# A change to a kernel

A Trainium2 kernel in raw Bass. Each change is traced through the code before it is run; then its result is given, and at the end why.

## The inputs

From the reference program:

~~~python
kernel_name = 'mk_prb_d2_jaxref_r8_61ae59'
~~~

The reference program's inputs, by name, type and shape:

~~~text
L0_attn_x: float32 [4, 512, 128]
L0_attn_down_w: float32 [128, 256]
L0_attn_down_b: float32 [256]
L0_attn_up_w: float32 [256, 128]
L0_attn_up_b: float32 [128]
L0_attn_wq: float32 [256, 256]
L0_attn_wk: float32 [256, 256]
L0_attn_wv: float32 [256, 256]
L0_attn_wo: float32 [256, 256]
L0_attn_W1: float32 [2, 128, 128]
L0_attn_b1: float32 [2, 1, 128]
L0_attn_ttt_ln_w: float32 [2, 128]
L0_attn_ttt_ln_b: float32 [2, 128]
L0_attn_lr_w: float32 [2, 1, 256]
L0_attn_lr_b: float32 [2]
L0_attn_tok_idx: float32 [16]
L0_attn_post_w: float32 [256]
L0_attn_post_b: float32 [256]
L0_attn_ln_w: float32 [256]
L0_attn_ln_b: float32 [256]
L0_ffn_cn_w1: float32 [128, 128]
L0_ffn_cn_b1: float32 [128]
L0_ffn_cn_w2: float32 [128, 64]
L0_ffn_cn_b2: float32 [64]
L0_ffn_cn_w3: float32 [64, 32]
L0_ffn_cn_b3: float32 [32]
L0_ffn_cn_w4: float32 [32, 1]
L0_ffn_cn_b4: float32 [1]
L0_ffn_gc_w1: float32 [128, 64]
L0_ffn_gc_b1: float32 [64]
L0_ffn_gc_w2: float32 [64, 32]
L0_ffn_gc_b2: float32 [32]
L0_ffn_gc_w3: float32 [32, 1]
L0_ffn_gc_b3: float32 [1]
L0_ffn_adaptive_range: float32 [1]
L1_attn_W_x: float32 [256, 128]
L1_attn_b_x: float32 [256]
L1_attn_W_g: float32 [256, 128]
L1_attn_b_g: float32 [256]
L1_attn_conv_w: float32 [256, 1, 3]
L1_attn_conv_b: float32 [256]
L1_attn_A_raw: float32 [256, 16]
L1_attn_B_ssm: float32 [256, 16]
L1_attn_C_ssm: float32 [256, 16]
L1_attn_W_dt: float32 [256, 128]
L1_attn_b_dt: float32 [256]
L1_attn_W_out: float32 [128, 256]
L1_attn_b_out: float32 [128]
L1_attn_ln_g: float32 [128]
L1_attn_ln_b: float32 [128]
L1_ffn_gate_w: float32 [128, 8]
L1_ffn_w1: float32 [8, 128, 64]
L1_ffn_b1: float32 [8, 64]
L1_ffn_w2: float32 [8, 64, 128]
L1_ffn_b2: float32 [8, 128]
~~~

## The kernel

This version passes the check below. Parts that the changes do not touch are left out, as marked.

~~~python
import math
from contextlib import ExitStack
import concourse.bass as bass
import numpy as np
from concourse import mybir
F32 = mybir.dt.float32
U32 = mybir.dt.uint32
ACT = mybir.ActivationFunctionType
ALU = mybir.AluOpType
AX = mybir.AxisListType.X
P = 128
B, L, D = 4, 512, 128
TOK = B * L
NT = TOK // P
TPB = L // P
H, F, K = 2, 128, 16
HD = H * F
STEPS = L // K
# ... lines 19 to 23 left out
NCH = L // TC
# ... lines 25 to 75 left out
def build(nc, a, const, out):
    ctx = ExitStack()
    with ctx, nc.allow_non_contiguous_dma(reason="bias columns and token regrouping"):
        at, ncol = constant_columns()
        taken = set()
        def unique(name):
            while name in taken:
                name += "_"
            taken.add(name)
# ... lines 85 to 98 left out
        region1 = sb("region1", [P, 2 * B * L])
# ... lines 100 to 146 left out
def layer0_in(nc, a, const, out, g):
# ... lines 148 to 150 left out
    with ExitStack() as c:
# ... lines 152 to 188 left out
        with ExitStack() as c1:
# ... lines 190 to 222 left out
            def scan_constants(ch, dve):
# ... lines 224 to 227 left out
                ch.link(nc.vector.tensor_tensor(m0.ti[:], con("inv")[:, 0:K], m0.tok[:], ALU.add))
# ... lines 229 to 234 left out
                ch.mark(nc.vector.tensor_reduce(m0.wmean[:], m0.w0[:], AX, ALU.add))
                dve.wait_ge(biases_read, 5)
                ch.mark(nc.vector.tensor_reduce(m0.bmean[:], m0.b1r[:], AX, ALU.add))
# ... lines 238 to 242 left out
                for h in range(H):
                    ch.mark(nc.vector.tensor_scalar(m0.w0c[:, h, :], m0.w0[:, h, :], m0.wmean[:, h:h + 1], None, ALU.subtract))
                ch.link(nc.vector.tensor_scalar(m0.bias0[:], m0.b1r[:], m0.bmean[:, 0:1], None, ALU.subtract))
                dve.sem_inc(biases_read, 1)
            with nc.Block() as block:
# ... lines 248 to 297 left out
                def _(dve):
# ... lines 299 to 313 left out
                    def turned_copy(b):
                        dve.wait_ge(xnT_mm, b + 1)
                        ch.mark(nc.vector.tensor_copy(xnT[:, b * L:(b + 1) * L], bank[4 + b][:, :]))
                        turned_at.append(ch.n)
                    for b in range(B):
# ... lines 319 to 321 left out
                        for i in range(b * TPB, (b + 1) * TPB):
                            nc.vector.tensor_scalar(xn[:, i, :], xt[:, i, :], mv[:, i, 0:1], rstd[:, i:i + 1],
                                                    ALU.subtract, ALU.mult).then_inc(xn_done, 1)
# ... lines 325 to 329 left out
                    for n in range(8):
                        t, m = divmod(n, 2)
                        dve.wait_ge(sig_done, n + 1)
                        if n == 2:
                            dve.wait_ge(proj_in, loads[proj_in])
                            for h in range(H):
                                nc.vector.tensor_tensor(w4[:, :, h, F:2 * F], w4[:, :, h, 0:F],
                                                        wv[:, :, h * F:h * F + F], ALU.subtract).then_inc(w4_done, 1)
                            nc.vector.tensor_scalar(lrb[:], lrb[:], 0.5, None, ALU.mult).then_inc(biases_read, 1)
                        nc.vector.scalar_tensor_tensor(out=hT[:, m, t * 512:(t + 1) * 512], in0=bank[n % 4][:, :],
                                                       scalar=down_b[:, m:m + 1], in1=sig[:, n % 2, :],
                                                       op0=ALU.add, op1=ALU.mult).then_inc(hT_done, 1)
                    ch.link(nc.vector.tensor_reduce(mean[:], xnT[:, :].rearrange("p (b l) -> p b l", b=B), AX, ALU.add))
                    nc.vector.tensor_scalar(mean[:], mean[:], 1.0 / L, None, ALU.mult).then_inc(mean_done, 1)
# ... lines 344 to 351 left out
                    nc.vector.tensor_tensor(up_bias[:], bank[4][0:D, HD:HD + 1], upb_raw[:], ALU.add).then_inc(biases_read, 1)
# ... lines 353 to 358 left out
                    nc.vector.tensor_scalar(alpha[:], alpha[:], arange[:, 0:1], 0.1, ALU.mult, ALU.add).then_inc(coefs_done, 1)
                    for cyc in range(CYC):
                        for b in range(B):
# ... lines 362 to 372 left out
                            if cyc + 1 < CYC:
                                ins = nc.vector.tensor_tensor(xs[cyc + 1][:, cols(b)], xs[cyc][:, cols(b)], move[:, b % 2, :], ALU.add)
                            else:
                                ins = nc.vector.scalar_tensor_tensor(out=ffnT[:, cols(b)], in0=xs[cyc][:, cols(b)],
                                                                     scalar=up_bias[:, 0:1], in1=move[:, b % 2, :],
                                                                     op0=ALU.add, op1=ALU.add)
                            ins.then_inc(upd, 1)
                @block.tensor
                def _(pe):
# ... lines 382 to 430 left out
                    for n in range(8):
                        t, m = divmod(n, 2)
# ... lines 433 to 501 left out
                def _(act):
                    left = units()
                    def rows_of(i, h):
# ... lines 505 to 509 left out
                        act.activation(stage[:, i % 2, h, 3 * F:RC], src[:, 3 * F:RC], ACT.Tanh, bias=lrb[:, h:h + 1],
                                       scale=0.5).then_inc(lr_done, 1)
                    def fill():
                        rows_of(*next(left))
                    def gelu(dst, src, bias, mm, count, done):
                        act.wait_ge(mm, count)
                        act.activation(dst, src, ACT.Gelu, bias=bias).then_inc(done, 1)
# ... lines 517 to 523 left out
                    def couple(cyc, b):
# ... lines 525 to 528 left out
                        act.activation(tanh[:, b, :], wide(b)[:, :], ACT.Tanh, bias=half_b4[:], scale=0.5).then_inc(layer_act[3], 1)
# ... lines 530 to 534 left out
                        act.activation(coup[:, b, :], tanh[:, b, :], ACT.Identity, bias=alpha[:, b:b + 1],
                                       scale=beta[:, 0:1]).then_inc(coupled, 1)
# ... lines 537 to 539 left out
                    for b in range(B):
                        act.wait_ge(stats_done, b + 1)
                        s = slice(b * TPB, (b + 1) * TPB)
                        act.activation(std[:, s], mv[:, s, 1], ACT.Sqrt, bias=con("eps5")).then_inc(std_done, 1)
                    act.wait_ge(down_in, loads[down_in])
                    act.wait_ge(proj_in, loads[proj_in])
                    for n in range(8):
# ... lines 547 to 549 left out
                        act.activation(sig[:, n % 2, :], bank[n % 4][:, :], ACT.Sigmoid,
                                       bias=down_b[:, n % 2:n % 2 + 1]).then_inc(sig_done, 1)
# ... lines 552 to 568 left out
                    act.activation(gf[:], bank[6][:, 0:B], ACT.Tanh, bias=half_gb3[:], scale=0.5).then_inc(gc_act, 1)
# ... lines 570 to 589 left out
                def _(pool):
# ... lines 591 to 596 left out
                    for cyc in range(CYC):
                        for b in range(B):
# ... lines 599 to 609 left out
                            nc.gpsimd.tensor_tensor(tws[cyc + 1][:, cols(b)], tws[cyc][:, cols(b)], turn[:, b % 2, :],
                                                    ALU.subtract).then_inc(turn_done, 1)
# ... lines 612 to 622 left out
def ttt(nc, a, g):
# ... lines 624 to 630 left out
    with ExitStack() as c:
# ... lines 632 to 658 left out
        with nc.Block() as block:
# ... lines 660 to 773 left out
            def _(act):
# ... lines 775 to 786 left out
                def z_deviation(s):
                    act.wait_ge(var_done, s + 1)
                    nc.scalar.activation(std[:], mv[:, 1:2], ACT.Sqrt, bias=con("eps6")).then_inc(std_done, 1)
                def zbar_deviation(t):
                    act.wait_ge(bvar_done, t + 1)
                    nc.scalar.activation(bstd[:], bmv[:, 1:2], ACT.Sqrt, bias=con("eps6")).then_inc(bstd_done, 1)
                def scaled(s):
                    act.wait_ge(rr_done, s + 1)
                    act.wait_ge(v_order, MARKS * s + GY)
                    nc.scalar.activation(gyr[:], gy[:], ACT.Copy, scale=rr[:, 0:1]).then_inc(gyr_done, 1)
# ... lines 797 to 822 left out
            def _(pool):
                def prep(s, p):
# ... lines 825 to 829 left out
                    nc.gpsimd.tensor_tensor(cc[:, p % 2, :], gd[:], ggb[:], ALU.add).then_inc(cc_done, 1)
                    wait(pool, ob_done, s - 3)
                    nc.gpsimd.tensor_tensor(xqb[:, p, :], rows[:, p, R2:3 * F], gbr[:], ALU.add).then_inc(xqb_done, 1)
# ... lines 833 to 835 left out
                def output(t, p):
                    pool.wait_ge(brs_done, t + 1)
                    pool.sem_inc(waited, 1)
                    nc.gpsimd.tensor_scalar(xh[:], raw[:, p % 2, :], bmv[:, 0:1], brs[:, 0:1], ALU.subtract,
# ... lines 840 to 846 left out
                    nc.gpsimd.tensor_tensor(ob[:, p % 2, :], xg[:], xqb[:, p, :], ALU.add).then_inc(ob_done, 1)
# ... lines 848 to 857 left out
            def _(dve):
                def plain():
                    dve.sem_inc(waited, 1)
                def query_mask(s, p, read):
# ... lines 862 to 864 left out
                    nc.vector.scalar_tensor_tensor(out=pm[:, p % 2, :], in0=prep_bank[:, R2:R2 + P], scalar=1.0,
                                                   in1=tim[:], op0=ALU.add, op1=ALU.mult).then_inc(mask_done, 1)
                def pair_mask(s, p):
                    dve.wait_ge(gram_mm, s + 2)
                    nc.vector.scalar_tensor_tensor(out=pair[:, p % 2, :], in0=prep_bank[:, R2 + P:R2 + 2 * P],
                                                   scalar=1.0, in1=blkt[:], op0=ALU.add, op1=ALU.mult).then_inc(pair_done, 1)
# ... lines 871 to 880 left out
                def gradient(s, p, zbar, left):
# ... lines 882 to 900 left out
                    mark(nc.vector.scalar_tensor_tensor(out=pz, in0=z, scalar=mean, in1=g2[:],
                                                        op0=ALU.subtract, op1=ALU.mult))
# ... lines 903 to 906 left out
                    nc.vector.tensor_scalar(rr[:], rows[:, p, 3 * F:RC], 1.0, r[:, 0:1], ALU.add, ALU.mult).then_inc(rr_done, 1)
                    dve.wait_ge(cc_done, s + 1)
                    gys = mark(nc.vector.scalar_tensor_tensor(out=gy[:], in0=pz, scalar=r[:, 0:1], in1=cc[:, p % 2, :],
                                                              op0=ALU.mult, op1=ALU.add))
# ... lines 911 to 914 left out
                    need(mark(nc.vector.scalar_tensor_tensor(out=junk[:], in0=z, scalar=mean, in1=gy[:],
                                                             op0=ALU.subtract, op1=ALU.mult, accum_out=es[:])))
# ... lines 917 to 921 left out
                    nc.vector.scalar_tensor_tensor(out=grad[:, p % 2, :], in0=z, scalar=sc[:, 0:1], in1=gyr[:],
                                                   op0=ALU.mult, op1=ALU.subtract).then_inc(grad_done, 1)
# ... lines 924 to 934 left out
def layer0_out(nc, a, g):
# ... lines 936 to 938 left out
    with ExitStack() as c:
# ... lines 940 to 949 left out
        on = lambda n, s: 0 <= n - s < NT
        with nc.Block() as block:
# ... lines 952 to 959 left out
            def _(dve):
# ... lines 961 to 963 left out
                for n in range(TURNS):
# ... lines 965 to 971 left out
                    for part, ks in enumerate(((0, 1), (2,))):
                        ks = [k for k in ks if on(n, norms[k][0])]
                        if part and ks:
                            nc.vector.tensor_tensor(xt[:, ix, :], xt[:, ix, :], bank[5 - p][:, 0:D], ALU.add).then_inc(stats, 1)
# ... lines 976 to 994 left out
                    if on(n, 6):
                        nc.vector.tensor_scalar(xn1[:, ix, :], xt[:, ix, :], mv[:, p, 2, 0:1], rs[:, p, 2:3],
                                                ALU.subtract, ALU.mult).then_inc(norm_done, 1)
            @block.scalar
            def _(act):
                for n in range(TURNS):
                    p = n % 2
                    def deviation(part, ks):
                        act.wait_ge(var_done, 2 * n + 1 + part)
                        nc.scalar.activation(std[:, p, ks], mv[:, p, ks, 1], ACT.Sqrt, bias=con("eps5")).then_inc(std_done, 1)
# ... lines 1005 to 1017 left out
                    if on(n, 0):
                        nc.scalar.activation(yn[:, p, :], at[:, tile(n), :], ACT.Identity, bias=shift[:, p, 0:1],
                                             scale=rs[:, p, 0:1]).then_inc(act_norms, 1)
                    if on(n, 3):
                        nc.scalar.activation(y2[:, p, :], bank[3 - p][:, 0:HD], ACT.Identity, bias=shift[:, p, 1:2],
                                             scale=rs[:, p, 1:2]).then_inc(act_norms, 1)
# ... lines 1024 to 1060 left out
class Layer1:
    def __init__(self, nc, sb, sem, ffnT, region1):
# ... lines 1063 to 1069 left out
        self.bx, self.bg, self.bd, self.cb = (sb(n, [P, 2]) for n in ("bx", "bg", "bd", "cb"))
        self.cw = sb("cw", [P, 2, 3])
# ... lines 1072 to 1079 left out
    def load(self, eng, a):
# ... lines 1081 to 1092 left out
        for dst, name in ((self.bx, "b_x"), (self.bg, "b_g"), (self.bd, "b_dt"), (self.cb, "conv_b")):
            get(dst[:], A(name).rearrange("(k p) -> p k", k=2))
        get(self.cw[:], A("conv_w").rearrange("(k p) o w -> p k (o w)", k=2))
        for dst, name in ((self.out_b, "b_out"), (self.lng, "ln_g"), (self.lnb, "ln_b")):
            get(dst[:], A(name).partition_broadcast(P))
        for dst, name in ((self.a_raw, "A_raw"), (self.b_ssm, "B_ssm"), (self.c_ssm, "C_ssm")):
            get(dst[:], A(name).rearrange("(k p) s -> p k s", k=2))
        eng.wait_ge(self.cleared, 1)
        for q in range(4):
            get(self.b2[32 * q:32 * q + 2, :], M("b2")[2 * q:2 * q + 2])
    def clear(self, nc):
        nc.gpsimd.memset(self.b2[:], 0.0).then_inc(self.cleared, 1)
        for v in (self.win, self.wst, self.d0, self.kpad):
            nc.gpsimd.memset(v[:], 0.0).then_inc(self.cleared, 1)
def layer1(nc, a, out, g):
    sb, sem, con, bank, m1 = g["sb"], g["sem"], g["con"], g["bank"], g["m1"]
    xt, xn1, xn1T, lna_d = g["xt"], g["xn1"], g["xn1T"], g["lna_d"]
    gT, win, wst, d0, kpad, wT, w_outT = m1.gT, m1.win, m1.wst, m1.d0, m1.kpad, m1.wT, m1.w_outT
    a_raw, b_ssm, c_ssm, cw, cb = m1.a_raw, m1.b_ssm, m1.c_ssm, m1.cw, m1.cb
    NBC = B * NCH
    NU = 2 * B
    with ExitStack() as c:
        uT = sb("uT", [P, 2, TOK], c=c)
        shift, mx, sm = sb("fshift", [P, NT], c=c), sb("mx", [P, NT], c=c), sb("sm", [P, NT], c=c)
        idx = sb("idx", [P, NT, 8], U32, c=c)
        he = sb("he", [P, 8, 512], c=c)
        region1 = m1.region1
        gate = region1[:, :].rearrange("p (n l) -> p n l", n=NU)
        v = region1[:, :].rearrange("p (j n) -> p j n", j=NG)
        yT = region1[:, :].rearrange("p (k t) -> p k t", k=2)
        region2 = sb("region2", [P, NU * L], c=c)
        ab = region2[:, :].rearrange("p (n l) -> p n l", n=NU)
        wtap = region2[:, 0:NG * P].rearrange("p (j c) -> p j c", j=NG)
        W = 2 * (L + 2)
        region3 = sb("region3", [P, W + 4 * L], c=c)
        ub = region3[:, 0:W].rearrange("p (n l) -> p n l", n=2)
        cv, df = (region3[:, W + 2 * L * i:W + 2 * L * (i + 1)].rearrange("p (n l) -> p n l", n=2) for i in range(2))
        lg, ex, top, idf = (he[:, 0, NT * 8 * i:NT * 8 * (i + 1)].rearrange("p (i e) -> p i e", e=8) for i in range(4))
        x2 = region3[:, 0:2 * TC * NG].rearrange("p (c j) -> p c j", j=NG)
        ex2 = region3[:, 2 * TC * NG:3 * TC * NG].rearrange("p (j r) -> p j r", j=NG)
        state_flat = uT[:, :, :].rearrange("p k t -> p (k t)")
        state = state_flat.rearrange("p (j b c) -> p j b c", j=NG, b=B)
        region4 = sb("region4", [P, NBC * NG], c=c)
        lnar = region4[:, 0:NG * NS].rearrange("p (j s) -> p j s", j=NG)
        kex = region4[:, NG * NS:NG * NS + 2 * TC * NS].rearrange("p (k t s) -> p k t s", k=2, t=TC)
        gt = region4[:, 0:NT * P].rearrange("p (i q e) -> p i q e", i=NT, q=4)
        ybuf = region4[:, :].rearrange("p (n j) -> p n j", n=NBC)
        z = win[:, 0:NT, :]
        zg = win[:, NT:2 * NT, :]
        rl = he[:, 7, :]
        dtr, dtl = sb("dtr", [P, 2, B], c=c), sb("dtl", [P, 2], c=c)
        dt, t1 = sb("dt", [P, 2], c=c), sb("t1", [P, 2, NS], c=c)
        asp, bsp, lna, cbs = (sb(n, [P, 2, NS], c=c) for n in ("asp", "bsp", "lna", "cbs"))
        lnac, cbc, a32 = sb("lnac", [P, NG], c=c), sb("cbc", [P, NG], c=c), sb("a32", [P, NG], c=c)
        st, mv = sb("fst", [P, NT, 6], c=c), sb("fmv", [P, NT, 2], c=c)
        std, rs = sm, mx
        S = lambda *names: tuple(sem(n, c) for n in names)
        gate_mm, mx_done, ex_done, gates_done, gt_mm, gT_done, moe_order = S(
            "gate_mm", "mx_done", "ex_done", "gates_done", "gt_mm", "gT_done", "moe_order")
        up_mm, pick_mm, he_done, gated, down_mm, y_done = S("e_up", "e_pick", "he_done", "gated", "e_down", "y_done")
        w_mm, w_done, pads, u_mm, g_mm, dt_mm = S("mix_tr", "mix_cp", "pads", "u_mm", "g_mm", "dt_mm")
        u_done, gate_done, conv_done, diff_done, blend_in, uT_done = S(
            "u_done", "gate_done", "conv_done", "diff_done", "blend_in", "uT_done")
        abs_done, relu_done, exp_done, ln_done = S("abs_done", "relu_done", "exp_done", "ln_done")
        a_stage, lna_done, t1_done, kex_stage = S("a_stage", "lna_done", "t1_done", "kex_stage")
        v_order, lna_out, lna_in, lnac_done, win_done, a32_done, d0_done = S(
            "ssm_v", "lna_out", "lna_in", "lnac_done", "win_done", "a32_done", "d0_done")
        v_done, x2_done, ex2_stage, wst_done, taps = S(
            "v_done", "x2_done", "ex2_stage", "wst_done", "taps")
        in_mm, scanned, y_mm, y_cp, y_tr = S("in_mm", "scanned", "y_mm", "y_cp", "y_tr")
        pool_stage, o_mm, var_done, std_done, shift_done, zn_done, stored = S(
            "pool_stage", "o_mm", "fvar_done", "fstd_done", "fshift_done",
            "zn_done", "stored")
        sum_done = [sem(f"sum_done_{e}", c) for e in ("pool", "vector")]
        half = lambda k: slice(k * P, (k + 1) * P)
        row = lambda b: slice(b * L, (b + 1) * L)
        quad = lambda q: slice(32 * q, 32 * q + 32)
        own = lambda q, k: slice(32 * q + TC * k, 32 * q + TC * k + TC)
        GJ = 512 // NBC
        group = lambda m: slice(GJ * m, GJ * m + GJ)
        out_banks, down_banks = bank[0:4], (bank[0], bank[1], bank[0], bank[4])
        pick_bank = lambda t, q: bank[(6, 7, 2, 3)[q] if t < 3 else 6 + q % 2]
        def scale_add(nc, eng, m):
            ts = slice(4 * m, 4 * m + 4)
            tt = nc.gpsimd.tensor_tensor if m < 2 else nc.vector.tensor_tensor
            eng.wait_ge(zn_done, 4 * m + 4)
            mine = sum_done[m // 2]
            tt(zg[:, ts, :], z[:, ts, :], m1.lng[:, None, :].broadcast_to([P, 4, D]), ALU.mult).then_inc(mine, 1)
            eng.wait_ge(mine, 2 * (m % 2) + 1)
            eng.wait_ge(y_done, m + 1)
            tt(zg[:, ts, :], zg[:, ts, :], xt[:, ts, :], ALU.add).then_inc(mine, 1)
        with nc.Block() as block:
            @block.tensor
            def _(pe):
                def up(t, q):
                    n = 4 * t + q
                    tok = slice(t * 512, t * 512 + 512)
                    if n >= 2:
                        pe.wait_ge(he_done, n - 1)
                    else:
                        pe.wait_ge(relu_done, NU - 1 + n)
                    nc.tensor.matmul(bank[4 + n % 2][:, :], m1.w1[:, q, :], xn1T[:, tok], start=True, stop=True).then_inc(up_mm, 1)
                def picks(t, qs):
                    tok = slice(t * 512, t * 512 + 512)
                    pe.wait_ge(gT_done, 4)
                    pe.wait_ge(gate_done, NU)
                    if t:
                        pe.wait_ge(gated, 4 * t + (qs[0] if t == 3 else 0))
                    for q in qs:
                        two = slice(32 * q, 32 * q + 2)
                        nc.tensor.matmul(pick_bank(t, q)[:, :], con("pick")[two, :], gT[two, tok], start=True, stop=True).then_inc(pick_mm, 1)
                def down(t):
                    pe.wait_ge(gated, 4 * t + 4)
                    s, v = ((u_done, NU), (u_done, NU), (y_done, 1), (he_done, 16))[t]
                    pe.wait_ge(s, v)
                    for i in range(4):
                        dst = down_banks[t][:, i * P:(i + 1) * P]
                        nc.tensor.matmul(dst, gT[:, t * 512 + i * P:t * 512 + (i + 1) * P], m1.b2[:], start=True, stop=False)
                        for q in range(4):
# ... lines 1212 to 1233 left out
                def u_product(n):
                    b, k = divmod(n, 2)
                    if n >= 2:
                        pe.wait_ge(u_done, n - 1)
                    nc.tensor.matmul(bank[n % 2][:, :], wT[:, 0, half(k)], xn1T[:, row(b)], start=True, stop=True).then_inc(u_mm, 1)
                def gate_product(n):
                    b, k = divmod(n, 2)
                    if n >= 2:
                        pe.wait_ge(gate_done, n - 1)
                    nc.tensor.matmul(bank[2 + n % 2][:, :], wT[:, 1, half(k)], xn1T[:, row(b)], start=True, stop=True).then_inc(g_mm, 1)
                def dt_product(n):
                    b, k = divmod(n, 2)
                    if n >= 2:
                        pe.wait_ge(relu_done, n - 1)
                    nc.tensor.matmul(bank[4 + n % 2][:, :], wT[:, 2, half(k)], xn1T[:, row(b)], start=True, stop=True).then_inc(dt_mm, 1)
# ... lines 1249 to 1269 left out
                for n in range(4, NU):
# ... lines 1271 to 1277 left out
                for n in range(NU):
# ... lines 1279 to 1284 left out
                    if n == 3:
                        pe.wait_ge(gT_done, 1)
                        turn_gates(2)
                        pe.wait_ge(gT_done, 2)
                        turn_gates(3)
                    if n == 5:
                        u_product(5)
                u_product(6)
                up(0, 0)
                u_product(7)
                up(0, 1)
                picks(0, range(4))
                up(0, 2)
                up(0, 3)
                for t in (1, 2):
                    up(t, 0)
                    up(t, 1)
                    picks(t, range(4))
                    down(t - 1)
                    up(t, 2)
                    up(t, 3)
                down(2)
                pe.wait_ge(win_done, 8)
                pe.wait_ge(v_done, 2)
                pe.wait_ge(y_done, 3)
                for m in range(4):
                    chunk_in(m)
                up(3, 0)
                up(3, 1)
                picks(3, (0, 1))
                for m in range(4, 8):
                    chunk_in(m)
                pe.wait_ge(wst_done, 8)
                pe.wait_ge(taps, 4)
                for n in range(8):
                    chunk_out(n)
                pe.wait_ge(y_cp, 7)
                up(3, 2)
                pe.wait_ge(y_cp, 8)
                up(3, 3)
                picks(3, (2, 3))
                for m in range(4):
                    pe.wait_ge(y_tr, m + 1)
                    for k in range(2):
                        out_product(k, m)
                down(3)
            @block.scalar
            def _(act):
                def hidden(t, q):
                    n = 4 * t + q
                    act.wait_ge(up_mm, n + 1)
                    if t >= 2:
                        act.wait_ge(down_mm, t - 1)
                    nc.scalar.activation(he[:, n % 8, :], bank[4 + n % 2][:, :], ACT.Gelu, bias=m1.b1[:, q:q + 1]).then_inc(he_done, 1)
                def u_tile(n):
                    act.wait_ge(u_mm, n + 1)
                    if n >= 2:
# ... lines 1342 to 1347 stand in the diff
                def result(n):
                    act.wait_ge(y_mm, n + 1)
                    if n == 0:
                        act.wait_ge(kex_stage, 4)
                    nc.scalar.activation(ybuf[:, :, group(n)].rearrange("p n j -> p j n"),
                                         bank[4 + n % 2][:, :].rearrange("p (j n) -> p j n", j=GJ), ACT.Copy).then_inc(y_cp, 1)
                act.wait_ge(a_stage, 1)
                nc.scalar.activation(asp[:], asp[:], ACT.Exp, scale=-1.0).then_inc(a_stage, 1)
                for n in range(4):
                    act.wait_ge(w_mm, n + 1)
                    dst = wT[:, n, :] if n < 3 else w_outT[:].rearrange("p k d -> p (k d)")
                    nc.scalar.activation(dst, bank[n][:, 0:HD], ACT.Copy).then_inc(w_done, 1)
                act.wait_ge(pads, 1)
                u_tile(0)
                u_tile(1)
                for n in range(NU):
                    act.wait_ge(g_mm, n + 1)
                    nc.scalar.activation(gate[:, n, :], bank[2 + n % 2][:, :], ACT.Sigmoid, bias=m1.bg[:, n % 2:n % 2 + 1]).then_inc(gate_done, 1)
                    if n == 3:
                        act.wait_ge(mx_done, 1)
                        nc.scalar.activation(ex, lg, ACT.Exp).then_inc(ex_done, 1)
                        u_tile(2)
                u_tile(3)
                for n in range(NU):
                    b, k = divmod(n, 2)
                    act.wait_ge(dt_mm, n + 1)
                    nc.scalar.activation(ab[:, n, :], bank[4 + n % 2][:, :], ACT.Abs, bias=m1.bd[:, k:k + 1]).then_inc(abs_done, 1)
                    if n:
                        act.wait_ge(relu_done, n)
                    nc.scalar.activation(rl, bank[4 + n % 2][:, :], ACT.Relu, bias=m1.bd[:, k:k + 1],
                                         accum_out=dtr[:, k, b:b + 1]).then_inc(relu_done, 1)
                    if n in (2, 5):
                        u_tile(4 + n // 5)
                u_tile(6)
                hidden(0, 0)
                hidden(0, 1)
                u_tile(7)
                hidden(0, 2)
                hidden(0, 3)
                act.wait_ge(abs_done, NU)
                nc.scalar.activation(ab, ab, ACT.Exp, scale=-1.0).then_inc(exp_done, 1)
                act.wait_ge(a_stage, 2)
                nc.scalar.activation(asp[:], asp[:], ACT.Ln, bias=1.0).then_inc(a_stage, 1)
                act.wait_ge(exp_done, 1)
                for k in range(2):
                    nc.scalar.activation(ab[:, k:NU:2, :], ab[:, k:NU:2, :], ACT.Ln, bias=1.0, accum_out=dtl[:, k:k + 1]).then_inc(ln_done, 1)
                act.wait_ge(lna_done, 1)
                nc.scalar.activation(t1[:], lna[:], ACT.Exp).then_inc(t1_done, 1)
                act.wait_ge(kex_stage, 2)
                nc.scalar.activation(kex, kex, ACT.Exp).then_inc(kex_stage, 1)
                for t in (1, 2):
                    for q in range(4):
                        hidden(t, q)
                act.wait_ge(lna_in, 128)
                act.wait_ge(m1.cleared, 5)
                for q in range(4):
                    for k in range(2):
                        nc.scalar.activation(win[quad(q), :, own(q, k)], lnar[quad(q), :, :], ACT.Exp,
                                             bias=con("shut")[quad(q), k:k + 1],
                                             scale=con("expo")[quad(q), :]).then_inc(win_done, 1)
# ... lines 1408 to 1410 left out
                nc.scalar.activation(a32[:], lnac[:], ACT.Exp, scale=float(TC)).then_inc(a32_done, 1)
# ... lines 1412 to 1418 left out
                for q in range(4):
                    nc.scalar.activation(wst[quad(q), :, own(q, 0)], ex2[quad(q), :, :], ACT.Identity,
                                         scale=con("head")[quad(q), 0:1]).then_inc(wst_done, 1)
                hidden(3, 0)
                hidden(3, 1)
                for n in range(8):
                    result(n)
                hidden(3, 2)
                hidden(3, 3)
                for m in range(4):
                    ts = slice(4 * m, 4 * m + 4)
                    act.wait_ge(var_done, m + 1)
                    nc.scalar.activation(std[:, ts], mv[:, ts, 1], ACT.Sqrt, bias=con("eps5")).then_inc(std_done, 1)
                    act.wait_ge(shift_done, m + 1)
                    for i in range(4 * m, 4 * m + 4):
                        nc.scalar.activation(z[:, i, :], z[:, i, :], ACT.Identity, bias=shift[:, i:i + 1], scale=rs[:, i:i + 1]).then_inc(zn_done, 1)
            @block.vector
            def _(dve):
                ch = Chain(dve, moe_order)
                wide = lambda x: x[:, :, None].broadcast_to([P, NT, NE])
                def gates():
                    logits = bank[7][:, 0:NT * NE].rearrange("p (i e) -> p i e", e=NE)
                    dve.wait_ge(gate_mm, 1)
                    ch.link(nc.vector.tensor_reduce(mx[:], logits, AX, ALU.max))
                    nc.vector.tensor_tensor(lg, logits, wide(mx[:, :]), ALU.subtract).then_inc(mx_done, 1)
                    dve.wait_ge(ex_done, 1)
                    ch.link(nc.vector.tensor_reduce(sm[:], ex, AX, ALU.add))
                    ch.link(nc.vector.reciprocal(sm[:], sm[:]))
                    ch.link(nc.vector.tensor_tensor(ex, ex, wide(sm[:, :]), ALU.mult))
                    for i in range(NT):
                        ch.mark(nc.vector.max(top[:, i, :], ex[:, i, :]))
                    dve.wait_ge(moe_order, ch.n)
                    for i in range(NT):
                        ch.mark(nc.vector.max_index(idx[:, i, :], top[:, i, :], ex[:, i, :]))
                    dve.wait_ge(moe_order, ch.n)
                    ch.link(nc.vector.tensor_copy(idf, idx[:]))
                    iota = con("iota8")[:, None, :].broadcast_to([P, NT, NE])
                    ch.mark(nc.vector.tensor_tensor(lg, iota, idf[:, :, 0:1].broadcast_to([P, NT, NE]), ALU.is_equal))
                    ch.mark(nc.vector.tensor_tensor(ex, iota, idf[:, :, 1:2].broadcast_to([P, NT, NE]), ALU.is_equal))
                    ch.link(nc.vector.tensor_tensor(sm[:], top[:, :, 0], top[:, :, 1], ALU.add))
                    ch.link(nc.vector.tensor_tensor(lg, ex, lg, ALU.add))
                    dve.wait_ge(pool_stage, 1)
                    nc.vector.tensor_tensor(gt[:, :, :, 0:2], lg.rearrange("p i (q e) -> p i q e", q=4),
                                            sm[:, :, None, None].broadcast_to([P, NT, 4, 2]), ALU.mult).then_inc(gates_done, 1)
                def gate_rows(k):
                    dve.wait_ge(gt_mm, k + 1)
                    nc.vector.tensor_copy(gT[:, k * 512:(k + 1) * 512], bank[6 + k % 2][:, :]).then_inc(gT_done, 1)
                def apply_gate(n):
                    dve.wait_ge(he_done, n + 1)
                    dve.wait_ge(pick_mm, n + 1)
                    nc.vector.tensor_tensor(he[:, n % 8, :], he[:, n % 8, :], pick_bank(n // 4, n % 4)[:, :], ALU.mult).then_inc(gated, 1)
                def add_experts(t):
                    dve.wait_ge(down_mm, t + 1)
                    dve.wait_ge(pool_stage, 2)
# ... lines 1473 to 1484 stand in the diff
                    dve.wait_ge(conv_done, 3 * n + 2)
                    nc.vector.scalar_tensor_tensor(out=cv[:, p, :], in0=ub[:, p, 2:L + 2], scalar=cw[:, k, 2:3], in1=cv[:, p, :],
# ... lines 1487 to 1494 stand in the diff
                dve.wait_ge(m1.w_in, 16 * m1.loads)
                w(nc.vector.tensor_scalar(asp[:], a_raw[:], -1.0, None, ALU.mult))
# ... lines 1497 to 1515 stand in the diff
                    nc.vector.transpose(v[:, :, half_n].rearrange("p j n -> p n j"),
                                        uT[:, :, i * TOK // 2:(i + 1) * TOK // 2].rearrange("p k (n r) -> p n k r", r=TC)).then_inc(v_done, 1)
                w(nc.vector.tensor_reduce(dt[:], dtr[:], AX, ALU.add))
                dve.wait_ge(ln_done, 2)
                dve.wait_ge(a_stage, 3)
                sc.mark(nc.vector.tensor_tensor(asp[:], bsp[:], asp[:], ALU.add))
                w(nc.vector.tensor_tensor(dt[:], dt[:], dtl[:], ALU.add))
                sc.mark(nc.vector.tensor_scalar(asp[:], asp[:], -1.0, None, ALU.mult))
                w(nc.vector.tensor_scalar(dt[:], dt[:], 1.0 / TOK, 0.001, ALU.mult, ALU.max))
                w(nc.vector.tensor_scalar(dt[:], dt[:], 2.0, None, ALU.min))
                nc.vector.tensor_tensor(lna[:], asp[:], dt[:, :, None].broadcast_to([P, 2, NS]), ALU.mult).then_inc(lna_done, 1)
                dve.wait_ge(lna_done, 1)
                nc.vector.transpose(lnac[:], lna[:].rearrange("p k s -> p (k s)")).then_inc(lnac_done, 1)
                for k in range(2):
                    nc.vector.tensor_tensor(kex[:, k, :, :], lna[:, k, None, :].broadcast_to([P, TC, NS]),
                                            con("ramp0")[:, :, None].broadcast_to([P, TC, NS]), ALU.mult).then_inc(kex_stage, 1)
                w(nc.vector.tensor_scalar(asp[:], asp[:], 1e-6, None, ALU.add))
                w(nc.vector.reciprocal(asp[:], asp[:]))
                apply_gate(4)
                add_experts(0)
                dve.wait_ge(t1_done, 1)
                w(nc.vector.tensor_scalar(t1[:], t1[:], -1.0, None, ALU.add))
                w(nc.vector.tensor_tensor(t1[:], t1[:], asp[:], ALU.mult))
                w(nc.vector.tensor_tensor(t1[:], t1[:], b_ssm[:], ALU.mult))
                w(nc.vector.tensor_tensor(cbs[:], t1[:], c_ssm[:], ALU.mult))
                sc.mark(nc.vector.transpose(cbc[:], cbs[:].rearrange("p k s -> p (k s)")))
                apply_gate(5)
                dve.wait_ge(lnac_done, 1)
                nc.vector.tensor_tensor(ex2, lnac[:, :, None].broadcast_to([P, NG, TC]),
                                        con("ramp1")[:, None, :].broadcast_to([P, NG, TC]), ALU.mult).then_inc(ex2_stage, 1)
                apply_gate(6)
                dve.wait_ge(kex_stage, 3)
                for k in range(2):
                    w(nc.vector.tensor_tensor(kex[:, k, :, :], kex[:, k, :, :], cbs[:, k, None, :].broadcast_to([P, TC, NS]), ALU.mult))
                    apply_gate(7 + k)
                add_experts(1)
                dve.wait_ge(m1.cleared, 5)
                nc.vector.tensor_reduce(kpad[:, 0:4:3, TC:2 * TC], kex, AX, ALU.add).then_inc(kex_stage, 1)
                apply_gate(9)
                dve.wait_ge(kex_stage, 4)
                for k in range(2):
                    pad = kpad[:, 2 * k, :]
                    window = bass.AP(tensor=pad.tensor, offset=pad.offset + TC,
                                     ap=[list(pad.ap[0]), [1, TC], [2 * TC, 2], [-1, TC]])
                    nc.vector.transpose(x2[:, TC * k:TC * k + TC, :], window).then_inc(x2_done, 1)
                    apply_gate(10 + k)
                add_experts(2)
                dve.wait_ge(ex2_stage, 2)
                nc.vector.tensor_tensor(ex2, ex2, cbc[:, :, None].broadcast_to([P, NG, TC]), ALU.mult).then_inc(ex2_stage, 1)
                dve.wait_ge(ex2_stage, 3)
                dve.wait_ge(d0_done, 1)
                for m in range(8):
                    js = group(m)
                    dve.wait_ge(in_mm, m + 1)
                    n = 512 - (m == 7)
                    w(nc.vector.tensor_tensor_scan(state_flat[:, 512 * m + 1:512 * m + 1 + n],
                                                   d0[:, js, :, :].rearrange("p j b c -> p (j b c)")[:, 0:n],
                                                   bank[m % 4][:, 0:n], 0.0, ALU.mult, ALU.add))
                    nc.vector.memset(state[:, js, :, 0], 0.0).then_inc(scanned, 1)
                    if m < 4:
                        nc.vector.tensor_scalar(wst[quad(m), :, own(m, 1)], ex2[quad(m), :, :],
                                                con("head")[quad(m), 1:2], None, ALU.mult).then_inc(wst_done, 1)
                apply_gate(12)
                apply_gate(13)
                dve.wait_ge(y_cp, 8)
                for b in range(B):
                    nc.vector.transpose(yT[:, :, row(b)].rearrange("p k (n r) -> p n k r", r=TC),
                                        ybuf[:, b * NCH:(b + 1) * NCH, :]).then_inc(y_tr, 1)
                apply_gate(14)
                apply_gate(15)
                for m in range(5):
                    if m == 4:
                        add_experts(3)
                    if m < 4:
                        ts = slice(4 * m, 4 * m + 4)
                        dve.wait_ge(o_mm, m + 1)
                        if m == 0:
                            dve.wait_ge(pool_stage, 3)
                        w(nc.vector.tensor_tensor(z[:, ts, :].rearrange("p i d -> p (i d)"), out_banks[m][:, :],
                                                  xn1[:, ts, :].rearrange("p i d -> p (i d)"), ALU.add))
                        for i in range(4 * m, 4 * m + 4):
                            sc.mark(nc.vector.bn_stats(st[:, i, :], z[:, i, :]))
                        dve.wait_ge(v_order, sc.n)
                        for i in range(4 * m, 4 * m + 4):
                            ins = nc.vector.bn_aggr(mv[:, i, :], st[:, i, :])
                        ins.then_inc(var_done, 1)
                    if m:
                        ts = slice(4 * m - 4, 4 * m)
                        dve.wait_ge(std_done, m)
                        w(nc.vector.reciprocal(rs[:, ts], std[:, ts]))
                        w(nc.vector.tensor_tensor(shift[:, ts], mv[:, ts, 0], rs[:, ts], ALU.mult))
                        nc.vector.tensor_scalar(shift[:, ts], shift[:, ts], -1.0, None, ALU.mult).then_inc(shift_done, 1)
                for m in range(2, 4):
                    scale_add(nc, dve, m)
            @block.gpsimd
            def _(pool):
# ... lines 1612 to 1626 stand in the diff
                for m in range(2):
                    scale_add(nc, pool, m)
            @block.sync
            def _(sp):
                sp.wait_ge(lna_done, 1)
                sp.dma_start(lna_d.rearrange("(k p) s -> p k s", k=2), lna[:]).then_inc(lna_out, 16)
                sp.wait_ge(lna_out, 16)
                for q in range(4):
                    for k in range(2):
                        src = lna_d.rearrange("(k q j) s -> q k j s", k=2, q=4)[q, k]
                        sp.dma_start(lnar[own(q, k)], src.partition_broadcast(TC)).then_inc(lna_in, 16)
                for m in (0, 2, 1, 3):
                    sp.wait_ge(sum_done[m // 2], 2 * (m % 2) + 2)
                    sp.dma_start(out[m].rearrange("(n p) d -> p n d", p=P), zg[:, 4 * m:4 * m + 4, :]).then_inc(stored, 16)
                sp.wait_ge(stored, 64)
_OUT = ((B, L, D), "float32")
def kernel(**inputs):
    import concourse.bacc as bacc
    from concourse.bass_utils import run_bass_kernel_spmd
    nc = bacc.Bacc("TRN2", target_bir_lowering=False, num_devices=1)
    arrays, aps = {}, {}
    for name, v in inputs.items():
        v = np.ascontiguousarray(v)
        arrays[f"in_{name}"] = v
        aps[name] = nc.dram_tensor(f"in_{name}", v.shape, mybir.dt.from_np(v.dtype), kind="ExternalInput").ap()
    arrays["in_constants"] = constants()
    const = nc.dram_tensor("in_constants", arrays["in_constants"].shape, F32, kind="ExternalInput").ap()
    out = nc.dram_tensor("out_0", _OUT[0], F32, kind="ExternalOutput").ap()
    build(nc, aps, const, out)
    r = run_bass_kernel_spmd(nc, [arrays], core_ids=[0])
    return r.results[0]["out_0"]
~~~

## The check

Each version is built for the chip and then run in the instruction-level simulator with its race detector on. The run must end, and the outputs must be finite and agree with the reference within bounds. A version can fail by a data race, a semaphore race, a deadlock, NaN or inf, wrong values, a read of memory that it has not written, or a refusal by the build. The simulator fills memory that was never written with NaN and refuses most reads of bytes that still belong to an earlier tile.

## Change 1, to the kernel above

~~~diff
--- before.py
+++ after.py
@@ -1342,6 +1342,11 @@
                         act.wait_ge(conv_done, 3 * (n - 1))
                         act.wait_ge(diff_done, n - 1)
                     nc.scalar.activation(ub[:, n % 2, 1:L + 1], bank[n % 2][:, :], ACT.Identity, bias=m1.bx[:, n % 2:n % 2 + 1]).then_inc(u_done, 1)
+                    act.wait_ge(u_done, n + 1)
+                    if n >= 2:
+                        act.wait_ge(uT_done, n - 1)
+                    nc.scalar.activation(cv[:, n % 2, :], ub[:, n % 2, 0:L], ACT.Identity, bias=cb[:, n % 2:n % 2 + 1],
+                                         scale=cw[:, n % 2, 0:1]).then_inc(conv_done, 1)
                 def tap_blocks(q):
                     nc.scalar.activation(wtap[quad(q), :, quad(q)], x2[quad(q), :, :].rearrange("p c j -> p j c"),
                                          ACT.Copy).then_inc(taps, 1)
@@ -1473,12 +1478,7 @@
                     rows = xt[:, 4 * t:4 * t + 4, :].rearrange("p i d -> p (i d)")
                     nc.vector.tensor_tensor(rows, rows, down_banks[t][:, :], ALU.add).then_inc(y_done, 1)
                 def conv(n):
-                    b, k = divmod(n, 2)
-                    p = n % 2
-                    dve.wait_ge(u_done, n + 1)
-                    if n >= 2:
-                        dve.wait_ge(uT_done, n - 1)
-                    nc.vector.tensor_scalar(cv[:, p, :], ub[:, p, 0:L], cw[:, k, 0:1], cb[:, k:k + 1], ALU.mult, ALU.add).then_inc(conv_done, 1)
+                    k, p = n % 2, n % 2
                     dve.wait_ge(conv_done, 3 * n + 1)
                     nc.vector.scalar_tensor_tensor(out=cv[:, p, :], in0=ub[:, p, 1:L + 1], scalar=cw[:, k, 1:2], in1=cv[:, p, :],
                                                    op0=ALU.mult, op1=ALU.add).then_inc(conv_done, 1)
@@ -1487,8 +1487,14 @@
                                                    op0=ALU.mult, op1=ALU.add).then_inc(conv_done, 1)
                 def blend(n):
                     b, k = divmod(n, 2)
+                    p = n % 2
+                    dve.wait_ge(conv_done, 3 * n + 3)
+                    nc.vector.tensor_tensor(df[:, p, :], ub[:, p, 1:L + 1], cv[:, p, :], ALU.subtract).then_inc(diff_done, 1)
+                    dve.wait_ge(diff_done, n + 1)
+                    dve.wait_ge(gate_done, n + 1)
+                    nc.vector.tensor_tensor(df[:, p, :], df[:, p, :], gate[:, n, :], ALU.mult).then_inc(blend_in, 1)
                     dve.wait_ge(blend_in, n + 1)
-                    nc.vector.tensor_tensor(uT[:, k, row(b)], cv[:, n % 2, :], df[:, n % 2, :], ALU.add).then_inc(uT_done, 1)
+                    nc.vector.tensor_tensor(uT[:, k, row(b)], cv[:, p, :], df[:, p, :], ALU.add).then_inc(uT_done, 1)
                 sc = Chain(dve, v_order)
                 w = sc.link
                 nc.vector.memset(ub, 0.0).then_inc(pads, 1)
@@ -1497,19 +1503,19 @@
                 nc.vector.tensor_tensor(asp[:], asp[:], a_raw[:], ALU.max).then_inc(a_stage, 1)
                 w(nc.vector.tensor_scalar(bsp[:], a_raw[:], 0.0, None, ALU.max))
                 conv(0)
+                blend(0)
                 conv(1)
+                blend(1)
                 gates()
-                blend(0)
                 for n in range(2, NU):
                     conv(n)
-                    blend(n - 1)
+                    blend(n)
                     if n in (2, 3):
                         gate_rows(2 * n - 4)
                         gate_rows(2 * n - 3)
                     if n >= 6:
                         apply_gate(2 * n - 12)
                         apply_gate(2 * n - 11)
-                blend(NU - 1)
                 dve.wait_ge(uT_done, NU)
                 for i in range(2):
                     half_n = slice(i * NBC // 2, (i + 1) * NBC // 2)
@@ -1612,15 +1618,6 @@
                 nc.gpsimd.memset(gt, 0.0).then_inc(pool_stage, 1)
                 pool.wait_ge(m1.w_in, 16 * m1.loads)
                 nc.gpsimd.tensor_tensor(xt[:], xt[:], m1.lnb[:, None, :].broadcast_to([P, NT, D]), ALU.add).then_inc(pool_stage, 1)
-                for n in range(NU):
-                    p = n % 2
-                    pool.wait_ge(conv_done, 3 * n + 3)
-                    if n >= 2:
-                        pool.wait_ge(uT_done, n - 1)
-                    nc.gpsimd.tensor_tensor(df[:, p, :], ub[:, p, 1:L + 1], cv[:, p, :], ALU.subtract).then_inc(diff_done, 1)
-                    pool.wait_ge(diff_done, n + 1)
-                    pool.wait_ge(gate_done, n + 1)
-                    nc.gpsimd.tensor_tensor(df[:, p, :], df[:, p, :], gate[:, n, :], ALU.mult).then_inc(blend_in, 1)
                 nc.gpsimd.tensor_tensor(xn1[:], xn1[:], m1.out_b[:, None, :].broadcast_to([P, NT, D]), ALU.add).then_inc(pool_stage, 1)
                 pool.wait_ge(ln_done, 2)
                 nc.gpsimd.memset(region2[:], 0.0).then_inc(pool_stage, 1)
~~~

### Trace

1. Hunks in order.
 - Hunk 1 (`u_tile`, ACT): adds an own wait `u_done >= n+1`, for n>=2 a wait `uT_done >= n-1`, and an Identity activation from `ub[:, n%2, 0:L]` to `cv[:, n%2, :]` with scale `cw[...,0:1]` and bias `cb`. It increments `conv_done`.
 - Hunk 2 (`conv`, DVE): removes the tap-0 `tensor_scalar` and its waits on `u_done` and `uT_done`. Taps 1 and 2 remain.
 - Hunk 3 (`blend`, DVE): gains the subtract into `df` (`diff_done`) and the multiply by `gate` (`blend_in`), with waits `conv_done 3n+3`, `diff_done n+1`, `gate_done n+1`.
 - Hunk 4 (DVE order): `blend(n)` directly after `conv(n)`; `blend(0)` and `blend(1)` before `gates()`; the trailing `blend(NU - 1)` is gone.
 - Hunk 5 (Pool): removes the loop that produced `df`.

2. Operands of the new activation. `ub`, `cv`, `cw`, `cb` are SBUF float32. Scale and bias are [P, 1] columns, which the Trainium skill's ScalarE page allows as pointer operands. Are `cw` and `cb` loaded before ACT reads them? ACT's first wait is `act.wait_ge(a_stage, 1)`. DVE raises that after `dve.wait_ge(m1.w_in, 16 * m1.loads)`, so the loads have landed. The halo column `ub[:, p, 0]` comes from `nc.vector.memset(ub, 0.0)`, awaited by `act.wait_ge(pads, 1)`. Columns 1 to L-1 come from the activation just before, closed by `act.wait_ge(u_done, n + 1)`. With NU = 8, k equals n%2 in both forms. These operands hold.

3. Overwriting in `u_tile(n)`, n>=2. `ub[n%2]` was last read by the subtract of n-2, covered by `act.wait_ge(diff_done, n - 1)` and by the taps behind it. `cv[n%2]` was last read by the uT add of n-2, covered by the new `uT_done >= n-1`, since `uT_done` is raised only by DVE in order n. For `u_tile(2)`: `uT_done >= 1`, which is `blend(0)`. Slot reuse itself is waited for.

4. Does the order now deadlock? ACT at gate tile n=3 waits `mx_done 1`, raised in `gates()`, after `blend(0)` and `blend(1)`. Those need `gate_done` 1 and 2 and tiles u_tile(0), u_tile(1), all issued earlier on ACT. `gates()` then gets `ex_done`, and ACT goes to `u_tile(2)`, needing `uT_done 1`: present.
 A middle trip: `u_tile(4)` after dt tile 2 needs `uT_done 3`, from `blend(2)`, which needs `gate_done 3`. PE's `pe.wait_ge(gT_done, 1)` at n=3 is fed by `gate_rows(0)` in DVE trip 2, before anything that needs u_tile(4).
 The last trips: DVE n=6 asks `apply_gate(0)` and `(1)`, needing `hidden(0,0)` and `hidden(0,1)`, which precede `u_tile(7)` on ACT. `u_tile(7)` needs `uT_done 6` = `blend(5)`, already past. The printed part shows no cycle. PE lines 1249 to 1277 are partly left out and are not judged.

5. The count of `conv_done`. Before the change, all three increments per n came from DVE, each waited for in turn, so the value 3n+j named one definite instruction. Now the increments have two sources: ACT adds one per tile in `u_tile`, DVE adds two in `conv`. Question: can ACT add its increment for n+1 before DVE has added its two for n?
 Initial trip: ACT runs `u_tile(0)` and then `u_tile(1)` back to back. For n=1 the `if n >= 2` waits are skipped. `u_tile(1)` waits only `u_mm 2`, met by `u_product(1)`, which also has no wait on `u_done`, and its own `u_done 2`. Nothing there waits for DVE's `conv(0)`.
 So after ACT's cv(0), value 1, two increments are unordered: DVE tap 1 of n=0, issued after `dve.wait_ge(conv_done, 3 * n + 1)` = 1, and ACT's cv(1).

6. Consequence for the next wait. `dve.wait_ge(conv_done, 3 * n + 2)` with n=0 asks for 2. It is meant to say that tap 1 has written `cv[:, 0, :]`. The value 2 can equally be cv(0) + cv(1), both from ACT, with tap 1 still in flight. The tap-2 instruction reads and rewrites `cv[:, 0, :]`. The Trainium skill's VectorE page says the DRAIN does not make a same-engine read-after-write safe, so DVE program order does not replace the wait.
 Likewise `dve.wait_ge(conv_done, 3 * n + 3)` = 3 in `blend(0)` can be met by cv(0), cv(1) and tap 1 without tap 2, and the subtract reads `cv[:, 0, :]`.

7. Is it only the first pair? For n=1: wait 4 has at most cv(0), cv(1) and two taps beneath it. `u_tile(2)` sits behind `mx_done`, so behind `blend(1)`, so waits 5 and 6 are exact. For n=2: ACT may issue `u_tile(2)` and then, after the remaining gate tiles, `u_tile(3)`, which needs `conv_done 6`, `diff_done 2`, `uT_done 2`, all from `blend(1)`. So cv(3) is unordered with taps 1 and 2 of n=2, and wait 8 is ambiguous in the same way. The same holds later, for example u_tile(4) against conv(3).

8. Rates for the first pair. By the skill's ScalarE formula an activation of 512 with a pointer operand takes about 0.7 us, so cv(1) lands roughly 1.2 to 1.5 us after cv(0). Two DVE taps take a similar time. The interleaving is genuinely open and no wait settles it.

9. Remaining places. `df`, `diff_done` and `blend_in` now live on DVE alone, each waited for before use, so their counts are exact. The removed Pool loop also kept Pool's `uT_done` wait; `df` reuse now follows DVE's own waits on `uT_done` via ACT's cv tile. `xn1 += out_b` on Pool moves earlier, bumping `pool_stage` to 3; PE's and DVE's waits on it at 2 and 3 keep a Pool order. Region2's memset still waits `ln_done 2`.

10. Weighing. No cycle, no illegal operand and no unwritten read appears. The fault is in `conv_done`: ACT and DVE both raise it, unordered, and the waits for 3n+2 and 3n+3 can be met by different increments. It exists in the ordering whatever the schedule, so a race detector meets it at tile 0. The unordered access to `cv` follows from it, making a data race the second choice. The forecast is a semaphore race on `conv_done`.

Verdict before the run: it fails with a semaphore race (chance of passing: 4 in 100).

### Result

The version failed with a semaphore race.

~~~text
SemaphoreRace: Activation (I-4416) increments semaphore 216:conv_done from 3 to 4 and is not ordered after DVE (I-4643)'s wait for it >= 2, which can be met by DVE (I-4641) (incremented it to 2) and also by this update: on hardware the wait may pass after either.
~~~

## Trying a fix

Steps 5 and 6 found this: I-4416 is an Activation tap-0 update, I-4643's wait for 2 is tap 2's, and I-4641 is tap 1 of tile 0. ACT needs its own count. `diff_done` becomes that semaphore, and DVE's subtract becomes `conv_done`'s third increment.

~~~diff
--- before.py
+++ after.py
@@ -1152,6 +1152,6 @@
         up_mm, pick_mm, he_done, gated, down_mm, y_done = S("e_up", "e_pick", "he_done", "gated", "e_down", "y_done")
         w_mm, w_done, pads, u_mm, g_mm, dt_mm = S("mix_tr", "mix_cp", "pads", "u_mm", "g_mm", "dt_mm")
-        u_done, gate_done, conv_done, diff_done, blend_in, uT_done = S(
-            "u_done", "gate_done", "conv_done", "diff_done", "blend_in", "uT_done")
+        u_done, gate_done, conv_done, tap0_done, blend_in, uT_done = S(
+            "u_done", "gate_done", "conv_done", "tap0_done", "blend_in", "uT_done")
         abs_done, relu_done, exp_done, ln_done = S("abs_done", "relu_done", "exp_done", "ln_done")
         a_stage, lna_done, t1_done, kex_stage = S("a_stage", "lna_done", "t1_done", "kex_stage")
@@ -1341,5 +1341,4 @@
                     if n >= 2:
                         act.wait_ge(conv_done, 3 * (n - 1))
-                        act.wait_ge(diff_done, n - 1)
                     nc.scalar.activation(ub[:, n % 2, 1:L + 1], bank[n % 2][:, :], ACT.Identity, bias=m1.bx[:, n % 2:n % 2 + 1]).then_inc(u_done, 1)
                     act.wait_ge(u_done, n + 1)
@@ -1347,5 +1346,5 @@
                         act.wait_ge(uT_done, n - 1)
                     nc.scalar.activation(cv[:, n % 2, :], ub[:, n % 2, 0:L], ACT.Identity, bias=cb[:, n % 2:n % 2 + 1],
-                                         scale=cw[:, n % 2, 0:1]).then_inc(conv_done, 1)
+                                         scale=cw[:, n % 2, 0:1]).then_inc(tap0_done, 1)
                 def tap_blocks(q):
                     nc.scalar.activation(wtap[quad(q), :, quad(q)], x2[quad(q), :, :].rearrange("p c j -> p j c"),
@@ -1480,8 +1479,8 @@
                 def conv(n):
                     k, p = n % 2, n % 2
-                    dve.wait_ge(conv_done, 3 * n + 1)
+                    dve.wait_ge(tap0_done, n + 1)
                     nc.vector.scalar_tensor_tensor(out=cv[:, p, :], in0=ub[:, p, 1:L + 1], scalar=cw[:, k, 1:2], in1=cv[:, p, :],
                                                    op0=ALU.mult, op1=ALU.add).then_inc(conv_done, 1)
-                    dve.wait_ge(conv_done, 3 * n + 2)
+                    dve.wait_ge(conv_done, 3 * n + 1)
                     nc.vector.scalar_tensor_tensor(out=cv[:, p, :], in0=ub[:, p, 2:L + 2], scalar=cw[:, k, 2:3], in1=cv[:, p, :],
                                                    op0=ALU.mult, op1=ALU.add).then_inc(conv_done, 1)
@@ -1489,7 +1488,7 @@
                     b, k = divmod(n, 2)
                     p = n % 2
+                    dve.wait_ge(conv_done, 3 * n + 2)
+                    nc.vector.tensor_tensor(df[:, p, :], ub[:, p, 1:L + 1], cv[:, p, :], ALU.subtract).then_inc(conv_done, 1)
                     dve.wait_ge(conv_done, 3 * n + 3)
-                    nc.vector.tensor_tensor(df[:, p, :], ub[:, p, 1:L + 1], cv[:, p, :], ALU.subtract).then_inc(diff_done, 1)
-                    dve.wait_ge(diff_done, n + 1)
                     dve.wait_ge(gate_done, n + 1)
                     nc.vector.tensor_tensor(df[:, p, :], df[:, p, :], gate[:, n, :], ALU.mult).then_inc(blend_in, 1)
~~~

Only DVE now raises `conv_done`, to 3n+1, 3n+2 and 3n+3, each awaited before the next; only ACT raises `tap0_done`. ACT's wait for 3(n-1) now covers the subtract of tile n-2, so `ub` stays protected. The number of semaphores is unchanged. The main risk is a left-out line that still names `diff_done`, or a deadlock through the left-out PE lines; both look unlikely, so a pass is expected. Chance of passing: 88 in 100.

The patched version passed the check.

The pass confirms that a count of its own for ACT's tap 0 removes the fault and that no printed or left-out line still needed `diff_done`; the deadlock feared in the forecast did not appear. The patched version was not run on a chip. The patch cures the fault. It holds ACT back no further: the subtract was already waited for, and ACT can still run ahead to cv(1). It gives up no part of the change, and the printed lines show no other place to mend.

## Why change 1 failed

The deciding rule is that of a wait for at least a count: an increment which the wait did not count, but which can meet it in place of one that it counted, is safe only when it is ordered after the wait, or after the increments that the wait counted.

In the passing kernel DVE alone raised `conv_done`, and each tap stood behind a wait for the step before.

A chip could be harmed: tap 2 could read stale `cv`. In this run the count shows cv(1) arriving late; the early case is not run.

The trace in hindsight. Step 5 decided it, and step 6 named the very wait, 2, in the message.

Step 7 is false in "all from `blend(1)`": `conv_done` 6 comes from tap 2 of `conv(1)`; only `diff_done` 2 and `uT_done` 2 are from `blend(1)`. Its claim about cv(3) survives.

Step 9's "PE's and DVE's waits on it at 2 and 3" is unsupported for PE: the printed `pool_stage` waits, 1, 2 and 3, are all DVE's. Left-out lines may hold others. Step 9 is also false in "DVE's own waits on `uT_done`": the change took that wait out of `conv`, and DVE waits for `uT_done` only after its loop. The reuse of `df` is ordered by ACT's wait `uT_done >= n - 1` before cv(n), which DVE's taps then wait for.

The result settles the doubt about tile 0. Later tiles and the data race on `cv` in step 10 are not reported. Step 4 left part of PE's order unjudged; the patched version, with the same order, passed. Step 8's timing was a rough estimate.

To carry over. When one step of a chain of counted increments moves to another engine, check whether its next increment can come before the old engine's remaining ones; if so, give that step its own semaphore, or order its next increment after the old engine's waits that do not count it, or after the increments that those waits count.
